# A change to a kernel

A Trainium2 kernel in raw Bass. Each change is traced through the code before it is run; then its result is given, and at the end why.

## The inputs

From the reference program:

~~~python
kernel_name = 'mk_adj_preln_d2_adj_r2_d2f1ac'
_drawn_inputs = setup_inputs
def setup_inputs(seed: int=0):
    np.random.seed(seed)
    _w = jnp.asarray
    def _rec_inputs():
        import jax
        import jax.numpy as jnp
        _gk = jax.random.key(seed)
        x = -0.000929 + 1 * jax.random.normal(jax.random.fold_in(_gk, 1), (8192, 128), jnp.float32)
        _a = jax.random.bernoulli(jax.random.fold_in(_gk, 2), 0.000976562, (8192, 8192))
        adj = _a.astype(jnp.int32)
        return (x, adj)
    x, adj = _rec_inputs()
    def _L0_gnn_setup():
        import jax, jax.numpy as jnp
        import numpy as np
        N = 4096
        D_IN = 128
        D_OUT = 128
        ALPHA = 0.2
        NEG = -9000000000000000.0
        key = jax.random.key(seed)
        k1, k2, k3, k4 = jax.random.split(key, 4)
        input = jax.random.normal(k1, (N, D_IN), dtype=jnp.float32)
        adj = jax.random.randint(k2, (N, N), 0, 2, dtype=jnp.int32)
        lim_w = 1.414 * np.sqrt(6.0 / (D_IN + D_OUT))
        W = jax.random.uniform(k3, (D_IN, D_OUT), jnp.float32, -lim_w, lim_w)
        lim_a = 1.414 * np.sqrt(6.0 / (2 * D_OUT + 1))
        a = jax.random.uniform(k4, (2 * D_OUT, 1), jnp.float32, -lim_a, lim_a)
        return {'input': input, 'adj': adj, 'W': W, 'a': a}
    _L0_gnn_all = _L0_gnn_setup()
    _L0_gnn_in = {k: v for k, v in _L0_gnn_all.items() if k in ('W', 'a')}
    del _L0_gnn_all
    def _L1_gnn_setup():
        import jax, jax.numpy as jnp
        import numpy as np
        N = 4096
        IN_F = 128
        OUT_F = 128
        ALPHA = 0.2
        NEG_INF = -9000000000000000.0
        key = jax.random.key(seed)
        k1, k2, k3, k4 = jax.random.split(key, 4)
        h = jax.random.normal(k1, (N, IN_F), dtype=jnp.float32)
        adj = jax.random.randint(k2, (N, N), 0, 2, dtype=jnp.int32)
        W = jax.random.normal(k3, (IN_F, OUT_F), dtype=jnp.float32) * (1.0 / np.sqrt(IN_F))
        limit = 1.414 * np.sqrt(6.0 / (2 * OUT_F + 1))
        a = jax.random.uniform(k4, (2 * OUT_F, 1), dtype=jnp.float32, minval=-limit, maxval=limit)
        return {'h': h, 'adj': adj, 'W': W, 'a': a}
    _L1_gnn_all = _L1_gnn_setup()
    _L1_gnn_in = {k: v for k, v in _L1_gnn_all.items() if k in ('W', 'a')}
    del _L1_gnn_all
    return {'x': x, 'adj': adj, 'L0_gnn_W': _L0_gnn_in['W'], 'L0_gnn_a': _L0_gnn_in['a'], 'L1_gnn_W': _L1_gnn_in['W'], 'L1_gnn_a': _L1_gnn_in['a']}
def setup_inputs(seed=0):
    import zlib
    import numpy as np
    out = dict(_drawn_inputs(seed))
    spreads = {}
    factors = {}
    for name, (base, spread) in spreads.items():
        noise = np.random.default_rng([zlib.crc32(name.encode()), seed]).standard_normal(out[name].shape)
        drawn = base * np.exp(spread * noise) if base else spread * noise
        out[name] = jnp.asarray(drawn.astype(out[name].dtype))
    for name, factor in factors.items():
        out[name] = (out[name] * factor).astype(out[name].dtype)
    return out
~~~

## The kernel

This version passes the check below. Parts that the changes do not touch are left out, as marked.

~~~python
from contextlib import ExitStack, contextmanager
import concourse.bass as bass
from concourse import mybir
P = 128
ALPHA = 0.2
NEG = -9000000000000000.0
EPS = 1e-5
ALU = mybir.AluOpType
ACT = mybir.ActivationFunctionType
F32 = mybir.dt.float32
BF16 = mybir.dt.bfloat16
I32 = mybir.dt.int32
U32 = mybir.dt.uint32
AX_X = mybir.AxisListType.X
D = 128
S2, S1 = D, D + 1
AUG = D + 2
ONE = D + 2
ROW = D + 4
CAND = 8
SLOTS = 32
DEG, OWN = SLOTS, SLOTS + 1
OWN_X = SLOTS + 4
OWN_S1 = OWN_X + D
REC = OWN_X + ROW
CW = 2048
BW = 512
BANKS = 2
W4 = 4
GROUPS = 4
LAG = 4
LOW = 256
def weights_stage(nc, const, W_dram, a_dram):
    L = len(W_dram)
    ident, waug = const["ident"], const["waug"]
    with ExitStack() as ctx:
# ... lines 37 to 43 left out
        turned = signal(nc, const, "w_turned")
        kept = signal(nc, const, "wt_kept")
        scored = signal(nc, const, "wa_scored")
        done = signal(nc, const, "waug_done")
# ... lines 48 to 55 left out
        def _(pool):
            nc.gpsimd.memset(ident[:], 0.0).then_inc(blank, 1)
            pool.wait_ge(blank, 1)
            nc.gpsimd.affine_select(out=ident[:], in_=ident[:], compare_op=ALU.not_equal, fill=1.0,
                                    base=0, pattern=[[-1, P]], channel_multiplier=1).then_inc(drawn, 1)
# ... lines 61 to 86 left out
def node_transform(nc, const, layer, x_dram, table, self_rows, s2_line, only_if=None):
    N = x_dram.shape[0]
    tag = "" if only_if is None else "again"
    Q = 4
    STEPS = N // (Q * P)
    x_v = x_dram.rearrange("(s q p) d -> s p q d", q=Q, p=P)
    t_v = table.rearrange("(s q p) d -> s p q d", q=Q, p=P)
    self_v = self_rows.rearrange("(s q p) d -> s p q d", q=Q, p=P)
    mean_wh = const["mean_wh"]
    ident, waug, eps = const["ident"], const["waug"], const["eps"]
    with ExitStack() as ctx:
        def sb(name, shape):
            return ctx.enter_context(nc.sbuf_tensor(f"{name}{tag}{layer}", shape, F32))
        def sem(name):
            return signal(nc, const, f"{name}{tag}{layer}")
        x_in = sb("x_in", [P, 2, Q, ROW])
# ... lines 103 to 112 left out
        ps_h = [ctx.enter_context(nc.psum_tensor(f"ps_h{b}_{tag}{layer}", [P, Q, P], F32)) for b in range(2)]
        ps_w = [ctx.enter_context(nc.psum_tensor(f"ps_w{b}_{tag}{layer}", [P, Q, 256], F32)) for b in range(2)]
        summed = sem("h_summed")
# ... lines 116 to 120 left out
        x_loaded = [sem(f"x_loaded{b}_") for b in range(2)]
# ... lines 122 to 125 left out
        stat = sem("stat")
        aggr = sem("aggr")
        rooted = sem("rooted")
        inverted = sem("inverted")
        normed = sem("normed")
        turned = sem("turned")
# ... lines 132 to 134 left out
        padded = sem("padded")
# ... lines 136 to 223 left out
def dense_attention(nc, const, layer, table, s2_line, adj, x_dram, dst, only_if=None):
    N = x_dram.shape[0]
    NB = N // P
    CW = 2048
    NCH = N // CW
# ... lines 229 to 232 left out
    ident = const["ident"]
    x_v = x_dram.rearrange("(t p) d -> t p d", p=P)
# ... lines 235 to 237 left out
    with ExitStack() as ctx:
        def sb(name, shape, dt=F32):
            return ctx.enter_context(nc.sbuf_tensor(f"{name}{layer}", shape, dt))
# ... lines 241 to 251 left out
        x_in = sb("d_x", [P, D])
        rden = sb("d_rden", [P, 1])
        o = sb("d_o", [P, D])
        low = sb("d_low", [P, D])
        ex = sb("d_ex", [P, D])
        res = sb("d_res", [P, D])
        fin = sb("d_fin", [P, D])
        ps_t = [ctx.enter_context(nc.psum_tensor(f"d_pst{b}_{layer}", [P, KQ, P], F32)) for b in range(2)]
        ps_o = ctx.enter_context(nc.psum_tensor(f"d_pso_{layer}", [P, ONE + 1], F32))
# ... lines 261 to 263 left out
        x_loaded = sem("d_x_loaded")
        x_free = sem("d_x_free")
        step = sem("d_step")
# ... lines 267 to 269 left out
        turned = sem("d_turned")
        kept = sem("d_kept")
        summed = sem("d_summed")
        o_step = sem("d_o_step")
        low_ready = sem("d_low_ready")
        ex_ready = sem("d_ex_ready")
        fin_ready = sem("d_fin_ready")
# ... lines 277 to 371 left out
def constants_stage(nc, const, N):
    NT = N // P
    GT = NT // GROUPS
    s = signals(nc, "const", ["c_blank", "c_drawn", "c_numbered", "c_moved"])
    blank, drawn, numbered, moved = s["c_blank"], s["c_drawn"], s["c_numbered"], s["c_moved"]
    col, lift, ones_bf, after = const["col"], const["lift"], const["ones_bf"], const["after"]
    with ExitStack() as ctx:
# ... lines 379 to 392 left out
        def _(pool):
# ... lines 394 to 396 left out
            nc.gpsimd.iota(col[0:1, :], [[0, N // LOW], [1, LOW]], base=0, channel_multiplier=0,
                           allow_small_or_imprecise_dtypes=True).then_inc(drawn, 1)
            nc.gpsimd.affine_select(out=lift[:], in_=lift[:], compare_op=ALU.not_equal, fill=float(N),
                                    base=0, pattern=[[-1, P]], channel_multiplier=1).then_inc(drawn, 1)
            nc.gpsimd.affine_select(out=after[:], in_=ones_bf[:], compare_op=ALU.is_ge, fill=0.0,
                                    base=0, pattern=[[-1, P]], channel_multiplier=1).then_inc(drawn, 1)
            nc.gpsimd.iota(const["falling"][:], [[-1, SLOTS]], base=SLOTS - 1, channel_multiplier=0,
                           allow_small_or_imprecise_dtypes=True).then_inc(drawn, 1)
            nc.gpsimd.iota(const["slot"][:], [[1, SLOTS]], base=0, channel_multiplier=0,
                           allow_small_or_imprecise_dtypes=True).then_inc(drawn, 1)
            nc.gpsimd.iota(const["first_row"][:], [[P, GT]], base=0, channel_multiplier=0,
                           allow_small_or_imprecise_dtypes=True).then_inc(drawn, 1)
        @block.sync
        def _(sp):
            sp.wait_ge(numbered, 1)
            sp.wait_ge(blank, 3)
            sp.dma_start(col[1:2, :], col_high[:]).then_inc(moved, 16)
            sp.wait_ge(moved, 16)
    finish(nc, s)
def pipeline_stage(nc, const, stage, x, adj, table, self_rows, records, out, scan=None, transform=False,
                   order=None, attend=None, lin=None, close=False):
    N = adj.shape[0]
    NT = N // P
    GT = NT // GROUPS
    NCH = N // CW
    BPC = CW // BW
    HPC = BPC // BANKS
    HALVES = N // BW // BANKS
    NBLK = N // BW
    ROUNDS = SLOTS // CAND
    OPS = 2 * ROUNDS + 1
# ... lines 428 to 433 stand in the diff
    A0, ASKIP = attend[1] if attend else (0, 0)
    AN = attend[2] if attend else 0
    M0, MSKIP = lin[0:2] if lin else (0, 0)
    MN = lin[2] if lin else 0
    ident, waug, eps, slot = const["ident"], const["waug"], const["eps"], const["slot"]
    mean_wh = const["mean_wh"]
    keys, crowded, cand = const["keys"], const["crowded"], const["cand"]
    rec, rec_all, near = const["rec"], const["rec_all"], const["near"]
    rec_f, all_f = rec[:].bitcast(F32), rec_all[:].bitcast(F32)
    count_of, head, taken_of = const["count_of"], const["head"], const["taken_of"]
    ps_keys, ps_o, ps_lin, ps_h = const["ps_keys"], const["ps_o"], const["ps_lin"], const["ps_h"]
    adj_in, edge, lin_rows = const["adj_in"], const["edge"], const["lin_rows"]
    mv_all, rstd_all, h_sums = const["mv_all"], const["rstd_all"], const["h_sums"]
    adj_v = adj.rearrange("(t p) (c w) -> t c p w", p=P, w=CW)
# ... lines 448 to 461 stand in the diff
        names += ["l_rooted", "l_inverted", "l_normed", "l_named", "l_turned", "l_relued", "l_multiplied", "l_ready"]
    if transform or close:
# ... lines 464 to 467 left out
    S = lambda n: s[n]
    with ExitStack() as ctx:
        def sb(name, shape, dt=F32):
            return ctx.enter_context(nc.sbuf_tensor(f"{name}_{stage}", shape, dt))
        if scan is not None:
            rest = sb("rest", [P, 2, NBLK * CAND])
            top = sb("top", [P, SLOTS])
        if transform:
            x_in = sb("x_in", [P, 2, Q, ROW])
# ... lines 477 to 483 left out
            x_v = x.rearrange("(s q p) d -> s p q d", q=Q, p=P)
            t_v = table[0].rearrange("(s q p) d -> s p q d", q=Q, p=P)
            self_v = self_rows.rearrange("(s q p) d -> s p q d", q=Q, p=P)
        if order is not None:
# ... lines 488 to 498 left out
        if attend:
            idx = [sb(f"idx{b}", [P, SLOTS], U32) for b in range(2)]
# ... lines 501 to 514 stand in the diff
            ex = sb("ex", [P, D])
# ... lines 516 to 521 stand in the diff
            std_all = sb("std_all", [P, MN])
            x_hat1 = sb("x_hat1", [P, 2, D])
            h_t1 = sb("h_t1", [P, D])
        if transform or close:
# ... lines 526 to 530 left out
        FIRST = max(2, LAG if order is not None else 0, ASKIP + 2 if attend else 0, MSKIP + 2 if lin else 0)
        LAST = min([STEPS] + [AN] * (attend is not None) + [MN] * (lin is not None)) - 2
        def steps(engine, body):
# ... lines 534 to 542 left out
            for i in range(hi, STEPS // 2):
                pair(i, 2 * i)
        def attends(at):
            return attend is not None and ASKIP <= at < AN
        def lins(at):
            return lin is not None and MSKIP <= at < MN
        @block.sync
        def _(sp):
            if order is not None:
                sp.dma_start(rec_f[:, :, OWN_X:REC], by_tile(self_rows)[:, order * GT:(order + 1) * GT, :]).then_inc(S("own_loaded"), 16)
            def near_is_there(step, b):
                got = sp.value_load(taken_of[0:1, bass.ds(step + A0, 1)], min_val=16, max_val=16 * SLOTS * NT)
                sp.wait_ge(S(f"gathered{b}"), got)
                sp.sem_inc(S("near_ready"), 1)
            def adj_chunks(step, chunks):
# ... lines 558 to 569 stand in the diff
                    return
                adj_chunks(step, range(NCH - 1))
# ... lines 572 to 579 stand in the diff
        @block.gpsimd
# ... lines 581 to 595 stand in the diff
                pool.wait_ge(S("own_loaded"), 16)
                pool.wait_ge(S("ids_drawn"), 1)
                for t in range(GT):
                    pool.indirect_dma_start(records, bass.IndirectOffsetOnAxis(ap=rank_i[:, t:t + 1], axis=0),
                                            rec[:, t, :], None, bounds_check=N - 1, oob_is_err=False).then_inc(S("rec_scattered"), 16)
            def load_records():
                pool.wait_ge(S("counts_ready"), 1)
                pool.wait_ge(S("rec_scattered"), 16 * GT)
                pool.dma_start(rec_all[:, order * GT:(order + 1) * GT, :],
                               by_tile(records)[:, order * GT:(order + 1) * GT, :]).then_inc(S("rec_loaded"), 16)
            def gather(step, i, b):
                here = step - ASKIP
                count = pool.value_load(count_of[0:1, bass.ds(step + A0, 1)], min_val=0, max_val=SLOTS)
                pool.wait_ge(S("idx_ready"), here + 1)
                pool.nop(nofuse=True)
                pool.wait_ge(S("parts_ready"), here + 1)
                pool.nop(nofuse=True)
                def one(k):
                    pool.indirect_dma_start(near[b][:, k, :], None, table[layer], bass.IndirectOffsetOnAxis(ap=idx[b][:, k:k + 1], axis=0),
                                            bounds_check=N - 1, oob_is_err=False).then_inc(S(f"gathered{b}"), 16)
                def slots_from(k):
                    with pool.If(count > k):
# ... lines 618 to 620 left out
                for k in range(W4):
                    one(k)
                yield
                slots_from(W4)
            def scatter(step, i, b, skip):
                here = step - skip
# ... lines 627 to 675 left out
        def _(dve):
# ... lines 677 to 679 left out
            def listing(n, step, b):
# ... lines 681 to 683 left out
                if n == 0:
                    dve.wait_ge(S("picked"), 2 + HALVES * step)
                    nc.vector.reduce_max(crowded[:, bass.ds(step, 1)], cand[:, b, :, CAND - 1], AX_X).then_inc(S("listed"), 1)
                elif n == OPS - 1:
                    dve.wait_ge(S("listed"), at)
                    nc.vector.tensor_copy(keys[:, bass.ds(step, 1), :].rearrange("p o k -> p (o k)"), top[:]).then_inc(S("listed"), 1)
# ... lines 690 to 698 left out
            def transforming(n, step, i, b):
                if n in (0, 1):
                    if n == 0:
                        dve.wait_ge(S(f"x_loaded{b}"), 16 * i + 16)
                    for q in (2 * n, 2 * n + 1):
                        nc.vector.bn_stats(stats[:, q, :], x_in[:, b, q, 0:D]).then_inc(S("stat"), 1)
                elif n in (2, 3):
                    dve.wait_ge(S("stat"), Q * step + 2 * (n - 1))
                    dve.nop(nofuse=True)
                    for q in (2 * n - 4, 2 * n - 3):
                        nc.vector.bn_aggr(mv[:, q, :], stats[:, q, :]).then_inc(S("aggr"), 1)
                elif n == 6:
                    dve.wait_ge(S("rooted"), step + 1)
                    nc.vector.reciprocal(rstd[:], std[:]).then_inc(S("inverted"), 1)
                elif n in (7, 8):
                    dve.wait_ge(S("inverted"), step + 1)
                    dve.wait_ge(S("turned"), step + 1)
                    for q in (2 * n - 14, 2 * n - 13):
                        op = nc.vector.tensor_scalar(x_hat[:, q, :], x_in[:, b, q, 0:D], mv[:, q, 0:1], rstd[:, q:q + 1],
# ... lines 718 to 724 stand in the diff
                a = step + A0
                deg = all_f[:, bass.ds(a, 1), DEG:DEG + 1].rearrange("p o d -> p (o d)")
                own_s1 = all_f[:, bass.ds(a, 1), OWN_S1:OWN_S1 + 1].rearrange("p o d -> p (o d)")
                own_x = all_f[:, bass.ds(a, 1), OWN_X:OWN_X + D].rearrange("p o d -> p (o d)")
                if n == 0:
                    dve.wait_ge(S("near_ready"), here + 1)
                    nc.vector.tensor_scalar(e[:], near[b][:, :, S2], own_s1, None, ALU.add).then_inc(S("step"), 1)
                    nc.vector.tensor_scalar(pen[:], slot[:], deg, BIG, ALU.is_lt, ALU.mult).then_inc(S("step"), 1)
                elif n == 1:
                    dve.wait_ge(S("step"), done + 1)
                    nc.vector.scalar_tensor_tensor(e[:], e[:], ALPHA, e[:], ALU.mult, ALU.max).then_inc(S("step"), 1)
                elif n == 2:
                    dve.wait_ge(S("step"), done + 3)
                    nc.vector.scalar_tensor_tensor(e[:], pen[:], NEG, e[:], ALU.add, ALU.min).then_inc(S("step"), 1)
                elif n == 3:
# ... lines 740 to 782 stand in the diff
                nc.vector.tensor_copy(idx[b][:], rec_all[:].bitcast(U32)[:, bass.ds(step + A0, 1), 0:SLOTS].rearrange("p o k -> p (o k)")).then_inc(S("idx_ready"), 1)
# ... lines 784 to 790 stand in the diff
                    mean = mv_all[:, bass.ds(m, 1), 0:1].rearrange("p o d -> p (o d)")
                    nc.vector.tensor_copy(out_idx[:, b:b + 1], rec_all[:].bitcast(U32)[:, bass.ds(m, 1), OWN:OWN + 1].rearrange("p o d -> p (o d)")).then_inc(S("l_named"), 1)
                    nc.vector.tensor_scalar(x_hat1[:, b, :], own_x, mean, rstd_all[:, bass.ds(m, 1)], ALU.subtract, ALU.mult).then_inc(S("l_normed"), 1)
            def order_rows():
# ... lines 795 to 804 left out
                nc.vector.tensor_tensor(member[:], const["falling"][:].unsqueeze(2).to_broadcast([P, SLOTS, GT]),
                                        bounded[:].unsqueeze(1).to_broadcast([P, SLOTS, GT]), ALU.is_equal).then_inc(S("member_ready"), 1)
                link(nc.vector.scalar_tensor_tensor(far[:], valid[:], -FAR, got, ALU.mult, ALU.add))
                link(nc.vector.tensor_scalar(rec[:, :, 0:SLOTS], far[:], FAR - N, None, ALU.add))
# ... lines 809 to 811 left out
                link(nc.vector.tensor_tensor_scan(upto[:], one[:].to_broadcast([P, SLOTS * GT]), ps_lin[:, 1, :SLOTS * GT], 0.0, ALU.mult, ALU.add))
                link(nc.vector.tensor_tensor(upto_own[:], upto[:], ps_lin[:, 0, :SLOTS * GT], ALU.subtract))
                link(nc.vector.tensor_tensor(upto_own[:], upto_own[:], member[:].rearrange("p c t -> p (c t)"), ALU.mult))
                link(nc.vector.reduce_sum(rank[:], upto_own[:].rearrange("p (c t) -> p t c", t=GT), AX_X))
                nc.vector.tensor_scalar(rank_i[:], rank[:], float(order * GT * P), None, ALU.add).then_inc(S("ranked"), 1)
                link(nc.vector.tensor_tensor(above[:], upto[0:1, :].rearrange("p (c t) -> p t c", t=GT)[:, GT - 1:GT, 0:SLOTS - 1].to_broadcast([1, GT, SLOTS - 1]),
                                             const["first_row"][:].unsqueeze(2).to_broadcast([1, GT, SLOTS - 1]), ALU.is_gt))
                mine = head[0:1, order * GT:(order + 1) * GT]
                link(nc.vector.reduce_sum(mine, above[:], AX_X))
                link(nc.vector.tensor_scalar(mine, mine, float(W4), None, ALU.max))
                link(nc.vector.tensor_copy(count_of[0:1, order * GT:(order + 1) * GT], mine))
                dve.sem_inc(S("counts_ready"), 1)
# ... lines 824 to 827 left out
            def take():
# ... lines 829 to 833 left out
                for b in range(2):
                    nc.vector.tensor_tensor_scan(taken_sum[0:1, b:n:2], const["one"][0:1, :].to_broadcast([1, n // 2]),
                                                 taken[0:1, b:n:2], 0.0, ALU.mult, ALU.add).then_inc(ts, 1)
                dve.wait_ge(ts, 3)
                nc.vector.tensor_copy(taken_of[0:1, lo:hi], taken_sum[0:1, 0:n]).then_inc(S("taken_ready"), 1)
            if transform:
                nc.vector.memset(rows[:], 1.0).then_inc(S("padded"), 1)
                nc.vector.memset(x_in[:, :, :, D:ROW], 0.0).then_inc(S("padded"), 1)
            if attend and not ASKIP:
                for b in range(2):
                    indices(b, b, None)
            if order is not None:
                order_rows()
            if attend:
                take()
            if lin:
                dve.wait_ge(S("l_rooted"), 1)
                nc.vector.reciprocal(rstd_all[:, M0 + MSKIP:M0 + MN], std_all[:, MSKIP:MN]).then_inc(S("l_inverted"), 1)
                dve.wait_ge(S("l_inverted"), 1)
            def body(step, i, b, at):
                for n in range(17):
                    if scan is not None and n < NBLK:
                        if n % BANKS == 0:
                            h = n // BANKS
                            dve.wait_ge(S("keyed"), HALVES * step + h + 1)
# ... lines 859 to 861 left out
                            op.then_inc(S("picked"), 1)
                    if scan is not None and n < OPS:
# ... lines 864 to 869 stand in the diff
                        indices(step + 2, b, at)
# ... lines 871 to 876 stand in the diff
            if transform or close:
                dve.wait_ge(S("relued" if transform else "l_relued"), GT if transform else MN - MSKIP + 1)
                width = GT if transform else NT
# ... lines 880 to 883 left out
                nc.vector.tensor_scalar(mean_wh[:], ps_o[:, 0:D], 1.0 / N, None, ALU.mult).then_inc(S("mean_ready"), 1)
            if close:
                nc.vector.reduce_max(flag[:], const["over"][:], AX_X).then_inc(S("flagged"), 1)
                dve.wait_ge(S("flags_summed"), 1)
# ... lines 888 to 893 stand in the diff
                act.sem_inc(S("edge_ready"), NCH)
            def sign(step, c):
                act.wait_ge(S(f"adj_loaded{c}"), 16 * step + 16)
                nc.scalar.activation(edge[:, c, :], adj_in[:, c, :], ACT.Sign).then_inc(S("edge_ready"), 1)
# ... lines 898 to 908 stand in the diff
                        act.wait_ge(S("keyed"), HALVES * step + HPC * (c + 1))
                        sign(step + 1, c)
                here = step - ASKIP
                there = step - MSKIP
                a, m = step + A0, step + M0
                if attends(at):
                    act.wait_ge(S("max_ready"), here + 1)
                    nc.scalar.activation(p_all[:], e[:], ACT.Exp, bias=neg_max[:, 0:1]).then_inc(S("exp_ready"), 1)
                if transform:
                    act.wait_ge(S("aggr"), Q * step + Q)
# ... lines 919 to 924 stand in the diff
                    def weigh(k):
                        for j in range(k, k + W4):
                            nc.scalar.activation(parts[:, j, :], near[b][:, j, 0:D], ACT.Copy, scale=p[:, j:j + 1])
                        if k + W4 < SLOTS:
# ... lines 929 to 947 stand in the diff
                if NCH > 3:
                    next_sign(3)
                if lins(at):
                    act.wait_ge(S("l_multiplied"), there + 2)
                    act.wait_ge(S("out_free"), there + 1)
                    nc.scalar.activation(lin_rows[:, b, 0:AUG], ps_lin[:, 1, 0:AUG], ACT.Copy).then_inc(S("l_ready"), 1)
                    nc.scalar.activation(all_f[:, bass.ds(m, 1), OWN_S1:OWN_S1 + 1].rearrange("p o d -> p (o d)"),
                                         ps_lin[:, 1, S1:S1 + 1], ACT.Copy).then_inc(S("l_ready"), 1)
                if transform:
                    wide = ps_lin[:].rearrange("p a (h w) -> p (a h) w", w=256)
                    act.wait_ge(S("multiplied"), step + 1)
                    act.wait_ge(S("row_free"), step + 1)
# ... lines 960 to 965 stand in the diff
                flat = member[:].rearrange("p c t -> p (c t)")
                pe.wait_ge(S("member_ready"), 1)
# ... lines 968 to 976 stand in the diff
                pe.sem_inc(S("turned"), 1)
            if lin:
# ... lines 979 to 989 stand in the diff
                        pe.wait_ge(S("picked"), HALVES * step + h + 1)
                        for w in range(BANKS):
# ... lines 992 to 994 left out
                        if h % HPC == 0:
                            pe.wait_ge(S("edge_ready"), NCH + NCH * step + c + 1)
# ... lines 997 to 1001 left out
                    if transform and h == 5 * HALVES // 8:
                        pe.wait_ge(S("normed"), step + 1)
# ... lines 1004 to 1021 stand in the diff
                if transform:
                    pe.wait_ge(S("relued"), step + 1)
                    wide = ps_lin[:].rearrange("p a (h w) -> p (a h) w", w=256)
                    for q in range(Q):
                        op = nc.tensor.matmul(wide[:, q, 0:AUG], h_t[:, q, :], waug[:, 0, :], start=True, stop=True)
                    op.then_inc(S("multiplied"), 1)
                if lins(at):
# ... lines 1029 to 1034 stand in the diff
            if close:
                pe.wait_ge(S("flagged"), 1)
                nc.tensor.matmul(ps_h[0:1, 0:1], flag[:], const["one"][:], start=True, stop=True).then_inc(S("flags_summed"), 1)
    finish(nc, s)
def gat_kernel(nc, x, adj, W0, a0, W1, a1, out):
    N = x.shape[0]
    NT = N // P
    GT = NT // GROUPS
# ... lines 1043 to 1047 left out
    with ExitStack() as ctx:
        def sb(name, shape, dt=F32):
            return ctx.enter_context(nc.sbuf_tensor(name, shape, dt))
        const = {
            "ident": sb("ident", [P, P]),
            "waug": sb("waug", [P, 2, AUG]),
            "eps": sb("eps", [P, 1]),
            "mean_wh": sb("mean_wh", [P, D]),
# ... lines 1056 to 1060 left out
        with ExitStack() as fast:
            def fb(name, shape, dt=F32):
                const[name] = fast.enter_context(nc.sbuf_tensor(name, shape, dt))
            def bank(name, shape):
                return fast.enter_context(nc.psum_tensor(name, shape, F32))
# ... lines 1066 to 1096 left out
            for g in range(1, GROUPS):
                first = (g - 1) * GT - LAG
                stage(f"s{g}", scan=g, order=g - 1,
                      attend=(0, (first, LAG if g == 1 else 0), GT),
# ... lines 1101 to 1129 left out
~~~

## The check

Each version is built for the chip and then run in the instruction-level simulator with its race detector on. The run must end, and the outputs must be finite and agree with the reference within bounds. A version can fail by a data race, a semaphore race, a deadlock, NaN or inf, wrong values, a read of memory that it has not written, or a refusal by the build. The simulator fills memory that was never written with NaN and refuses most reads of bytes that still belong to an earlier tile. The race detector takes semaphore waits and drains, with what follows from them, as order. Queue order serves between TensorE's matmuls and transposes, except in the row-tile case below; on another engine it does not order a compute instruction's write after an earlier compute instruction's read, whatever the distance. It also counts as data races, when nothing orders them, two engines on one PSUM bank and 32-partition quadrant, reads included; two matmuls from different row tiles of one tiling mode into one bank and quadrant; and two Pool instructions in which different Q7 cores both read or both write the same 16 partitions, the cores being counted from each operand's start partition. A wait on an engine's compute instruction covers its earlier compute instructions. Most reads of SBUF or PSUM bytes last written under another tensor's name are refused, padding included.

## Change 1, to the kernel above

~~~diff
--- before.py
+++ after.py
@@ -428,6 +428,7 @@
     BIG = -2.0 * NEG
     FAR = float(1 << 20)
     Q = 4
+    TURNS = 4
     STEPS = max(c for c in (GT if scan is not None or transform else 0,
                             attend[2] if attend else 0, lin[2] if lin else 0))
     layer = attend[0] if attend else 0
@@ -448,14 +449,14 @@
     by_tile = lambda ap: ap.rearrange("(t p) d -> p t d", p=P)
     names = ([f"adj_loaded{c}" for c in range(NCH)] + ["edge_ready", "keyed", "picked", "listed"] if scan is not None else [])
     if transform:
-        names += ["x_loaded0", "x_loaded1", "padded", "x_free", "stat", "aggr", "rooted", "inverted", "normed", "turned",
+        names += ["x_loaded0", "x_loaded1", "padded", "stat", "aggr", "rooted", "inverted", "normed", "turned",
                   "relued", "multiplied", "row_ready", "row_free", "stored0", "stored1"]
     if order is not None:
         names += ["own_loaded", "ids_drawn", "o_step", "member_ready", "counted", "ranked", "rec_scattered",
                   "rec_loaded", "counts_ready"]
     if attend:
         names += ["gathered0", "gathered1", "near_ready", "idx_ready", "step", "max_ready", "exp_ready", "p_ready",
-                  "parts_ready", "summed", "o_ready", "low_ready", "ex_ready", "fin_ready", "taken_ready", "taken_step"]
+                  "parts_ready", "summed", "o_ready", "low_ready", "ex_ready", "fin_ready", "fin_step", "taken_ready", "taken_step"]
     if lin or (attend and layer == 1):
         names += ["out_scattered0", "out_scattered1", "out_free"]
     if lin:
@@ -501,14 +502,14 @@
             taken = sb("taken", [1, NT])
             taken_sum = sb("taken_sum", [1, NT])
             pen = sb("pen", [P, SLOTS])
-            alone = sb("alone", [P, 1])
+            alone = sb("alone", [P, 2])
             base = sb("base", [P, D])
             e = sb("e", [P, SLOTS])
             neg_max = sb("neg_max", [P, 1])
             p_all = sb("p_all", [P, SLOTS])
             p = sb("p", [P, SLOTS])
             den = sb("den", [P, 1])
-            rden = sb("rden", [P, 1])
+            rden = sb("rden", [P, 2])
             parts = sb("parts", [P, SLOTS, D])
             o = sb("o", [P, D])
             low = sb("low", [P, D])
@@ -516,6 +517,7 @@
             res = sb("res", [P, D])
             fin = sb("fin", [P, 2, D])
             st = sb("st", [P, 6])
+            mv1 = sb("mv1", [P, 2])
         if lin or attend:
             out_idx = sb("out_idx", [P, 2], U32)
         if lin:
@@ -558,12 +560,9 @@
                 for c in chunks:
                     sp.wait_ge(S("edge_ready"), NCH * step + c + 1)
                     sp.dma_start(adj_in[:, c, :], adj_v[bass.ds(step + scan * GT, 1), c].rearrange("o p w -> (o p) w")).then_inc(S(f"adj_loaded{c}"), 16)
-            if transform:
-                sp.wait_ge(S("padded"), 2)
             def body(step, i, b, at):
-                if transform:
-                    sp.wait_ge(S("x_free"), step + 1)
-                    sp.dma_start(x_in[:, b, :, 0:D], x_v[bass.ds(step, 1)].rearrange("o p q d -> (o p) q d")).then_inc(S(f"x_loaded{b}"), 16)
+                if attends(at) and at == ASKIP:
+                    sp.wait_ge(S("taken_ready"), 1)
                 if scan is None:
                     if attends(at):
                         near_is_there(step, b)
@@ -572,8 +571,6 @@
                 if attends(at - 1):
                     near_is_there(step - 1, 1 - b)
                 adj_chunks(step, range(NCH - 1, NCH))
-            if attend:
-                sp.wait_ge(S("taken_ready"), 1)
             steps(sp, body)
             if scan is not None and attend:
                 near_is_there(STEPS - 1, 1)
@@ -581,15 +578,19 @@
         def _(pool):
             if transform:
                 pool.wait_ge(S("padded"), 2)
-                pool.sem_inc(S("x_free"), 2)
                 pool.sem_inc(S("row_free"), 2)
+                def load_x(step, b):
+                    pool.dma_start(x_in[:, b, :, 0:D], x_v[bass.ds(step, 1)].rearrange("o p q d -> (o p) q d")).then_inc(S(f"x_loaded{b}"), 16)
+                for b in range(2):
+                    load_x(b, b)
                 def body(step, i, b, at):
                     pool.wait_ge(S("row_ready"), 2 * step + 2)
                     pool.dma_start(t_v[bass.ds(step, 1)].rearrange("o p q d -> (o p) q d"), rows[:, b]).then_inc(S(f"stored{b}"), 16)
                     pool.dma_start(self_v[bass.ds(step, 1)].rearrange("o p q d -> (o p) q d"), x_in[:, b]).then_inc(S(f"stored{b}"), 16)
                     pool.wait_ge(S(f"stored{b}"), 32 * i + 32)
-                    pool.sem_inc(S("x_free"), 1)
                     pool.sem_inc(S("row_free"), 1)
+                    if at + 2 < GT:
+                        load_x(step + 2, b)
                 steps(pool, body)
             def order_records():
                 pool.wait_ge(S("ranked"), 1)
@@ -718,7 +719,8 @@
                                                      ALU.subtract, ALU.mult)
                     if n == 8:
                         op.then_inc(S("normed"), 1)
-            OWN_STEPS = 10 if layer == 0 else 8
+            OWN_STEPS = 7
+            FIN_STEPS = 4 if layer == 0 else 1
             def attending(n, step, i, b, at):
                 here = step - ASKIP
                 done = OWN_STEPS * here
@@ -740,43 +742,51 @@
                     dve.wait_ge(S("step"), done + 4)
                     nc.vector.tensor_reduce(neg_max[:], e[:], AX_X, ALU.max, negate=True).then_inc(S("max_ready"), 1)
                 elif n == 4:
-                    nc.vector.tensor_scalar(alone[:], deg, 0.0, None, ALU.is_equal).then_inc(S("step"), 1)
+                    nc.vector.tensor_scalar(alone[:, b:b + 1], deg, 0.0, None, ALU.is_equal).then_inc(S("step"), 1)
                 elif n == 5:
                     dve.wait_ge(S("exp_ready"), here + 1)
                     dve.wait_ge(S("step"), done + 5)
                     nc.vector.scalar_tensor_tensor(p[:], slot[:], deg, p_all[:], ALU.is_lt, ALU.mult, accum_out=den[:]).then_inc(S("p_ready"), 1)
                 elif n == 6:
                     dve.wait_ge(S("p_ready"), here + 1)
-                    nc.vector.tensor_scalar(den[:], den[:], alone[:, 0:1], None, ALU.add).then_inc(S("step"), 1)
+                    nc.vector.tensor_scalar(den[:], den[:], alone[:, b:b + 1], None, ALU.add).then_inc(S("step"), 1)
                 elif n == 7:
                     dve.wait_ge(S("step"), done + 6)
-                    nc.vector.reciprocal(rden[:], den[:]).then_inc(S("step"), 1)
+                    nc.vector.reciprocal(rden[:, b:b + 1], den[:]).then_inc(S("step"), 1)
                 elif n == 10:
                     if at + 2 < AN:
                         indices(step + 2, b, at)
-                elif n == 12:
+            def finishing(n, step, b):
+                here = step - ASKIP
+                done = FIN_STEPS * here
+                a = step + A0
+                own_x = all_f[:, bass.ds(a, 1), OWN_X:OWN_X + D].rearrange("p o d -> p (o d)")
+                if n == 8:
                     dve.wait_ge(S("summed"), here + 2)
-                    dve.wait_ge(S("step"), done + 7)
-                    nc.vector.tensor_scalar(o[:], ps_o[:, 0:D], rden[:, 0:1], None, ALU.mult).then_inc(S("o_ready"), 1)
-                elif n == 13:
+                    dve.wait_ge(S("step"), OWN_STEPS * (here + 1))
+                    nc.vector.tensor_scalar(o[:], ps_o[:, 0:D], rden[:, b:b + 1], None, ALU.mult).then_inc(S("o_ready"), 1)
+                elif n == 9:
                     dve.wait_ge(S("o_ready"), here + 2)
                     if layer == 1:
                         dve.wait_ge(S("out_free"), here + 1)
                         nc.vector.tensor_copy(out_idx[:, b:b + 1], rec_all[:].bitcast(U32)[:, bass.ds(a, 1), OWN:OWN + 1].rearrange("p o d -> p (o d)")).then_inc(S("fin_ready"), 1)
-                    nc.vector.scalar_tensor_tensor(res[:], o[:], 0.0, own_x, ALU.max, ALU.add).then_inc(S("step"), 1)
-                elif n == 14:
+                    nc.vector.scalar_tensor_tensor(res[:], o[:], 0.0, own_x, ALU.max, ALU.add).then_inc(S("fin_step"), 1)
+                elif n == 12:
                     dve.wait_ge(S("ex_ready"), here + 1)
-                    dve.wait_ge(S("step"), done + 8)
+                    dve.wait_ge(S("fin_step"), done + 1)
                     dst = fin[:, b, :] if layer == 1 else own_x
                     nc.vector.scalar_tensor_tensor(dst, ex[:], -1.0, res[:], ALU.add, ALU.add).then_inc(S("fin_ready"), 1)
-                elif n == 15 and layer == 0:
+                elif n == 13 and layer == 0:
                     dve.wait_ge(S("fin_ready"), here + 1)
                     dve.nop(nofuse=True)
-                    nc.vector.bn_stats(st[:], own_x).then_inc(S("step"), 1)
-                elif n == 16 and layer == 0:
-                    dve.wait_ge(S("step"), done + 9)
+                    nc.vector.bn_stats(st[:], own_x).then_inc(S("fin_step"), 1)
+                elif n == 14 and layer == 0:
+                    dve.wait_ge(S("fin_step"), done + 2)
                     dve.nop(nofuse=True)
-                    nc.vector.bn_aggr(mv_all[:, bass.ds(a, 1), :].rearrange("p o d -> p (o d)"), st[:]).then_inc(S("step"), 1)
+                    nc.vector.bn_aggr(mv1[:], st[:]).then_inc(S("fin_step"), 1)
+                elif n == 15 and layer == 0:
+                    dve.wait_ge(S("fin_step"), done + 3)
+                    nc.vector.tensor_copy(mv_all[:, bass.ds(a, 1), :].rearrange("p o d -> p (o d)"), mv1[:]).then_inc(S("fin_step"), 1)
             def indices(step, b, at):
                 if order is not None and at is not None and at + 2 == LAG:
                     dve.wait_ge(S("rec_loaded"), 16)
@@ -784,7 +794,7 @@
             def normalizing(n, step, b):
                 here = step - MSKIP
                 m = step + M0
-                if n == 8:
+                if n == 1:
                     dve.wait_ge(S("l_turned"), here + 1)
                     dve.wait_ge(S("out_free"), here + 1)
                     own_x = all_f[:, bass.ds(m, 1), OWN_X:OWN_X + D].rearrange("p o d -> p (o d)")
@@ -864,6 +874,8 @@
                         listing(n, step, 1 - b)
                     if transform:
                         transforming(n, step, i, b)
+                    if attends(at - 1):
+                        finishing(n, step - 1, 1 - b)
                     if attends(at):
                         attending(n, step, i, b, at)
                     elif n == 10 and attend and ASKIP <= at + 2 < AN:
@@ -871,6 +883,9 @@
                     if lins(at):
                         normalizing(n, step, b)
             steps(dve, body)
+            if attends(STEPS - 1):
+                for n in range(8, 16):
+                    finishing(n, STEPS - 1, 1)
             if scan is not None:
                 for n in range(OPS):
                     listing(n, STEPS, 1)
@@ -888,6 +903,8 @@
                 nc.vector.tensor_copy(const["overflow"][:], ps_h[0:1, 0:1]).then_inc(S("overflow_ready"), 1)
         @block.scalar
         def _(act):
+            if attend:
+                act.sem_inc(S("parts_ready"), 2)
             if lin:
                 nc.scalar.activation(std_all[:, MSKIP:MN], mv_all[:, M0 + MSKIP:M0 + MN, 1], ACT.Sqrt, bias=eps[:, 0:1]).then_inc(S("l_rooted"), 1)
             if scan is not None:
@@ -898,11 +915,11 @@
             if scan is not None:
                 for c in range(NCH):
                     sign(0, c)
-            if attend:
-                act.wait_ge(S("taken_ready"), 1)
-                if order is not None:
-                    act.wait_ge(S("counts_ready"), 1)
-                act.sem_inc(S("parts_ready"), 2)
+            def grow(here):
+                act.wait_ge(S("o_ready"), here + 2)
+                nc.scalar.activation(low[:], o[:], ACT.Relu, scale=-1.0).then_inc(S("low_ready"), 1)
+                act.wait_ge(S("low_ready"), here + 1)
+                nc.scalar.activation(ex[:], low[:], ACT.Exp, scale=-1.0).then_inc(S("ex_ready"), 1)
             def body(step, i, b, at):
                 def next_sign(c):
                     if scan is not None and at + 1 < GT:
@@ -919,6 +936,8 @@
                     nc.scalar.activation(std[:], mv[:, :, 1], ACT.Sqrt, bias=eps[:, 0:1]).then_inc(S("rooted"), 1)
                 next_sign(0)
                 if attends(at):
+                    if order is not None and at == LAG:
+                        act.wait_ge(S("counts_ready"), 1)
                     count = act.value_load(count_of[0:1, bass.ds(a, 1)], min_val=0, max_val=SLOTS)
                     act.wait_ge(S("p_ready"), here + 1)
                     act.wait_ge(S("summed"), here + 1)
@@ -929,19 +948,16 @@
                             with act.If(count > k + W4):
                                 weigh(k + W4)
                     weigh(0)
-                    nc.scalar.activation(base[:], mean_wh[:], ACT.Copy, scale=alone[:, 0:1]).then_inc(S("parts_ready"), 1)
+                    nc.scalar.activation(base[:], mean_wh[:], ACT.Copy, scale=alone[:, b:b + 1]).then_inc(S("parts_ready"), 1)
+                if attends(at - 1):
+                    grow(here - 1)
                 next_sign(1)
-                if attends(at):
-                    act.wait_ge(S("o_ready"), here + 2)
-                    nc.scalar.activation(low[:], o[:], ACT.Relu, scale=-1.0).then_inc(S("low_ready"), 1)
-                    act.wait_ge(S("low_ready"), here + 1)
-                    nc.scalar.activation(ex[:], low[:], ACT.Exp, scale=-1.0).then_inc(S("ex_ready"), 1)
-                if NCH > 2:
-                    next_sign(2)
                 if lins(at):
                     act.wait_ge(S("l_turned"), there + 3)
                     act.wait_ge(S("l_multiplied"), there + 1)
                     nc.scalar.activation(h_t1[:], ps_lin[:, 0, 0:D], ACT.Relu, accum_out=h_sums[:, bass.ds(m, 1)]).then_inc(S("l_relued"), 1)
+                if NCH > 2:
+                    next_sign(2)
                 if transform:
                     act.wait_ge(S("turned"), step + 2)
                     nc.scalar.activation(h_t[:], ps_h[:].rearrange("p (q n) -> p q n", q=Q), ACT.Relu, accum_out=h_sums[:, bass.ds(step, 1)]).then_inc(S("relued"), 1)
@@ -960,6 +976,8 @@
                     nc.scalar.activation(rows[:, b, :, 0:AUG], wide[:, :, 0:AUG], ACT.Copy).then_inc(S("row_ready"), 1)
                     nc.scalar.activation(x_in[:, b, :, D:D + 1], wide[:, :, S1:S1 + 1], ACT.Copy).then_inc(S("row_ready"), 1)
             steps(act, body)
+            if attends(STEPS - 1):
+                grow(STEPS - 1 - ASKIP)
         @block.tensor
         def _(pe):
             if order is not None:
@@ -968,9 +986,6 @@
                 nc.tensor.matmul(ps_lin[:, 0, :SLOTS * GT], const["after"][:], flat, start=True, stop=True)
                 nc.tensor.matmul(ps_lin[:, 1, :SLOTS * GT], const["ones_bf"][:], flat, start=True, stop=True).then_inc(S("counted"), 1)
             if attend:
-                pe.wait_ge(S("taken_ready"), 1)
-                if order is not None:
-                    pe.wait_ge(S("counts_ready"), 1)
                 pe.sem_inc(S("summed"), 1)
                 pe.sem_inc(S("o_ready"), 1)
             if transform:
@@ -979,11 +994,31 @@
                 pe.sem_inc(S("l_turned"), 2)
                 pe.sem_inc(S("l_multiplied"), 1)
                 pe.sem_inc(S("l_relued"), 1)
+            def count_at(step, at):
+                if order is not None and at == LAG:
+                    pe.wait_ge(S("counts_ready"), 1)
+                return pe.value_load(count_of[0:1, bass.ds(step + A0, 1)], min_val=0, max_val=SLOTS)
+            def add(turn, count, here):
+                def group(k, end):
+                    for j in range(k, k + W4):
+                        nc.tensor.matmul(ps_o[:, 0:D], ident[:], parts[:, j, :], start=j == 0, stop=False)
+                    if k + W4 < end:
+                        with pe.If(count > k + W4):
+                            group(k + W4, end)
+                if turn == 0:
+                    pe.wait_ge(S("parts_ready"), here + 3)
+                    pe.wait_ge(S("o_ready"), here + 1)
+                    group(0, W4)
+                else:
+                    with pe.If(count > turn * W4):
+                        group(turn * W4, SLOTS if turn == TURNS - 1 else (turn + 1) * W4)
+                if turn == TURNS - 1:
+                    nc.tensor.matmul(ps_o[:, 0:D], ident[:], base[:], start=False, stop=True).then_inc(S("summed"), 1)
             def body(step, i, b, at):
                 here = step - ASKIP
                 there = step - MSKIP
-                if attends(at):
-                    count = pe.value_load(count_of[0:1, bass.ds(step + A0, 1)], min_val=0, max_val=SLOTS)
+                if attends(at - 1):
+                    count = count_at(step - 1, at - 1)
                 for h in range(HALVES):
                     c = h // HPC
                     if scan is not None:
@@ -1004,18 +1039,9 @@
                         for q in range(Q):
                             op = nc.tensor.transpose(ps_h[:, q * P:(q + 1) * P], x_hat[:, q, :], ident[:])
                         op.then_inc(S("turned"), 1)
-                    if attends(at) and h == 5 * HALVES // 8:
-                        pe.wait_ge(S("parts_ready"), here + 3)
-                        pe.wait_ge(S("o_ready"), here + 1)
-                        def add(k):
-                            for j in range(k, k + W4):
-                                nc.tensor.matmul(ps_o[:, 0:D], ident[:], parts[:, j, :], start=j == 0, stop=False)
-                            if k + W4 < SLOTS:
-                                with pe.If(count > k + W4):
-                                    add(k + W4)
-                        add(0)
-                        nc.tensor.matmul(ps_o[:, 0:D], ident[:], base[:], start=False, stop=True).then_inc(S("summed"), 1)
-                    if lins(at) and h == 6 * HALVES // 8:
+                    if attends(at - 1) and h < TURNS:
+                        add(h, count, here - 1)
+                    if lins(at) and h == HALVES // 2:
                         pe.wait_ge(S("l_normed"), there + 1)
                         pe.wait_ge(S("l_relued"), there + 1)
                         nc.tensor.transpose(ps_lin[:, 0, 0:D], x_hat1[:, b, :], ident[:]).then_inc(S("l_turned"), 1)
@@ -1029,6 +1055,10 @@
                     pe.wait_ge(S("l_relued"), there + 2)
                     nc.tensor.matmul(ps_lin[:, 1, 0:AUG], h_t1[:], waug[:, 1, :], start=True, stop=True).then_inc(S("l_multiplied"), 1)
             steps(pe, body)
+            if attends(STEPS - 1):
+                count = count_at(STEPS - 1, STEPS - 1)
+                for turn in range(TURNS):
+                    add(turn, count, STEPS - 1 - ASKIP)
             if transform or close:
                 pe.wait_ge(S("h_widened"), 1)
                 nc.tensor.matmul(ps_o[:, 0:D], h_sum_wide[:], waug[:, 0 if transform else 1, 0:D], start=True, stop=True).then_inc(S("averaged"), 1)
~~~

### Trace

1. Hunks in order.
 - Constants: `TURNS = 4`.
 - Names: `x_free` goes, `fin_step` comes.
 - SBUF: `alone` and `rden` become [P, 2]; `mv1` is new.
 - SP: the x loads go; the `taken_ready` wait moves to `at == ASKIP`.
 - Pool: `load_x` into `x_in[:, b]`, two steps ahead.
 - DVE: `OWN_STEPS = 7` and `FIN_STEPS` 4 or 1. `finishing` for step-1 runs at n = 8..15 of the next body. `normalizing` moves from n = 8 to n = 1. A tail is added.
 - ACT: initial `parts_ready` inc without waits; `grow(here - 1)`; lin relu before `next_sign(2)`; a tail.
 - PE: `add` split over h = 0..3 for step-1, into `ps_o`; lin transpose at h = 4; a tail.

2. Sizes: N = 8192, NT = 64, GT = 16, NCH = 4, HALVES = 8, HPC = 2. The SBUF tensors grow by 16 bytes per partition, which needs no sum. `h < TURNS` lies inside 8 halves, so all four turns run.

3. x loading. `load_x(0,0)` and `load_x(1,1)` follow the `padded` wait. In body s, Pool waits `row_ready` 2s+2 and `stored{b}` 32i+32, then loads s+2. Could DVE still be reading `x_in[b]`? Its last read feeds `normed`, then `turned`, `relued`, `multiplied` and `row_ready`, so the chain covers it. At 14 and 15, `at + 2 < GT` is false. `x_loaded{b}` reaches 16(i+1), as DVE expects. Sixteen loads serve sixteen steps.

4. Counters on `step`: n0 gives 2, and n1, n2, n4, n6, n7 give 1 each, total 7. The waits done+1, +3, +4, +5, +6 fit. At n8 the finish of here waits 7(here+1), which includes its reciprocal. `fin_step` in layer 0: res, stats, aggr, copy = 4, with waits done+1, +2, +3; in layer 1 it is 1 of 1. All agree.

5. Single buffers now crossed by the next step. Is `den` overwritten at n5 of s+1 while the reciprocal of s reads it? The wait `done + 5` there needs every `step` increment issued so far, the reciprocal's among them. Is `p` overwritten while ACT weighs s? n5 waits for `exp_ready` of s+1, and that Exp stands after weigh(s) on ACT; a wait on an engine's compute instruction covers its earlier compute instructions. `p_all`: ACT waited for `p_ready` of s before the next Exp. `neg_max` and `e`: `exp_ready` of s was waited for at n5.

6. `alone[b]` is rewritten at n4 of s+2. Its ACT reader, `base`, ends in `parts_ready`. PE waits for that before `summed`, and DVE waits for `summed` at n8 of s+1. `rden[b]` is rewritten at n7 of s+2; its reader incremented `o_ready`, waited for at n9 of s+1. The two slots are needed, since n7 of s+1 precedes the n8 that uses the rden of s.

7. `o`, `low`, `ex`, `res`. The o of s comes after `ex_ready` of s-1 was waited for, so ACT's read of o is over. ACT writes `low` after `o_ready` of s, which follows that same `ex_ready`; the earlier read of `low` is covered. `ex` is overwritten after DVE's n12 read, because the `o_ready` increment of s comes later on DVE. Is `res` safe in layer 1, with no n13 wait? The following body's `step` waits cover the older n12. `st` is covered by `fin_step` at n15. `mv1` is written at n14, and its earlier copy is covered by the `step` waits of the body between.

8. Semaphore arithmetic, first trips. `summed` starts at 1, `o_ready` at 1, `parts_ready` at 2. For here = 0: weigh waits summed 1; parts_ready becomes 3. In the next body PE turn 0 waits 3 and o_ready 1, and turn 3 makes summed 2. DVE n8 waits 2 and makes o_ready 2, and grow(0) waits 2. For here = 1: weigh waits summed 2. At here = 7: PE waits 10 and 8, summed becomes 9, o_ready 9. The mixed incrementers of `o_ready` are ordered: DVE's first comes after PE's `summed` increments.

9. PE groups. Turn 0 adds j = 0..3 with start at j = 0; turn 1 adds 4..7 if count > 4; turn 2 adds 8..11; turn 3 nests from 12 to 32, then adds base with stop. No slot repeats. Key matmuls run between turns. A start there would clear bits only in its own bank, and `ps_o` is a separate PSUM tensor from `ps_keys`, `ps_h` and `ps_lin`. Their allocation lines are left out; the sliced sizes fit separate banks.

10. `count_of` before `counts_ready`. FIRST is 4 when order is given and ASKIP and MSKIP are 0, so step 4 may be in the dynamic loop, whose `at` is left out. Could the wait be missed? ACT has by then waited for `max_ready`, and PE, with a scan, for `picked`, both from DVE instructions after `order_rows` wrote `count_of`; without a scan PE has waited for `parts_ready`, which ACT gives after its `max_ready` wait. The read is ordered either way. Steps 0..3 read tiles of an earlier stage.

11. Cycle test, body s with scan. PE h = 0 wants weigh(s-1), which needs summed of s-2, made in PE body s-1. ACT weigh(s) wants PE h = 3 of s, which needs picks up to half 1 and edges signed in ACT body s-1. DVE n8 wants that h = 3, and DVE has already made picks n = 0..7. grow(s-1) then wants n8, and n12 wants grow. The rooted activation stands before weigh. DVE n0 wants `near_ready` of s, which SP gives after the first three adjacency chunks of s+1; these need signs from ACT body s-1. SP's `taken_ready` at ASKIP depends on `order_rows`; `own_loaded`, which `order_records` needs, is issued earlier. No cycle.

12. Lin. x_hat1 at n1 waits `l_turned` there+1, the transpose of there-2. PE h = 4 waits `l_normed`. ACT's relu waits that transpose, then signs chunk 2, whose keys are at h = 5. All forward. `std_all` is computed at the stage's head, so lin tiles come from an earlier stage, whose tail has finished them.

13. Pool in layer 1. Could `scatter` wait for `fin_ready` of s-1 before the rest of gather(s)? That would close a cycle, since fin of s-1 now comes after DVE n0 of s. The order of the Pool body is left out. `out_free` is waited at here+1, which would fit a two-slot scheme with a scatter lag of two, though its initial count is left out too. This stays open.

14. Tails. With AN = STEPS, DVE runs n = 8..15, PE four turns, ACT grow. If AN < STEPS, body AN handles it, being unrolled past LAST = AN-2. In a close stage PE writes `ps_o` after `h_widened`, which DVE can only give after any tail read of `ps_o`, if it stands in the printed order.

15. Weighing. The riskiest new access is `den` and `p` at n5 of the next step, closed by `step` at done+5 and `exp_ready` at here+1. The chief open risk is a hang through the unprinted Pool scatter order. The printed lines point to a pass.

Verdict before the run: it passes the check (chance of passing: 73 in 100).

### Result

The version passed the check.

## Why change 1 passed

A near version failed with a data race:

~~~text
RaceCondition: Single-core race (core 0)
WRITE(alone_drain) without proper synchronization with prior op READ(alone_drain) which is Activation instruction #1049, but this WRITE is only synchronized with Activation instructions through #1040.
Prior Instruction I-20930 : ACT Activation out=[dt.float32@base_drain_set:[[128, 128], [1, 128]]] in=[dt.float32@mean_wh_set:[[128, 128], [1, 128]], 0, dt.float32@alone_drain_set:[[1, 128], [1, 1]], 0] func=ActivationFunctionType.Copy  update:S[parts_ready_drain]++1
[cut]
~~~

From that version to this one:

~~~diff
--- before.py
+++ after.py
@@ -503,5 +503,5 @@
             taken_sum = sb("taken_sum", [1, NT])
             pen = sb("pen", [P, SLOTS])
-            alone = sb("alone", [P, 1])
+            alone = sb("alone", [P, 2])
             base = sb("base", [P, D])
             e = sb("e", [P, SLOTS])
@@ -743,5 +743,5 @@
                     nc.vector.tensor_reduce(neg_max[:], e[:], AX_X, ALU.max, negate=True).then_inc(S("max_ready"), 1)
                 elif n == 4:
-                    nc.vector.tensor_scalar(alone[:], deg, 0.0, None, ALU.is_equal).then_inc(S("step"), 1)
+                    nc.vector.tensor_scalar(alone[:, b:b + 1], deg, 0.0, None, ALU.is_equal).then_inc(S("step"), 1)
                 elif n == 5:
                     dve.wait_ge(S("exp_ready"), here + 1)
@@ -750,5 +750,5 @@
                 elif n == 6:
                     dve.wait_ge(S("p_ready"), here + 1)
-                    nc.vector.tensor_scalar(den[:], den[:], alone[:, 0:1], None, ALU.add).then_inc(S("step"), 1)
+                    nc.vector.tensor_scalar(den[:], den[:], alone[:, b:b + 1], None, ALU.add).then_inc(S("step"), 1)
                 elif n == 7:
                     dve.wait_ge(S("step"), done + 6)
@@ -949,5 +949,5 @@
                                 weigh(k + W4)
                     weigh(0)
-                    nc.scalar.activation(base[:], mean_wh[:], ACT.Copy, scale=alone[:, 0:1]).then_inc(S("parts_ready"), 1)
+                    nc.scalar.activation(base[:], mean_wh[:], ACT.Copy, scale=alone[:, b:b + 1]).then_inc(S("parts_ready"), 1)
                 if attends(at - 1):
                     grow(here - 1)
~~~

The place most easily broken is `alone`. ACT reads it in step s for `base` (`scale=alone[:, b:b + 1]`), and DVE rewrites it at n == 4 of a later step. In the kernel before the change, one column was enough: n == 12 of the same body waited for `summed` at `here + 2`. PE gives that only after waiting for `parts_ready`, which the `base` Copy increments. The change moves that wait to n == 8 of the next body, after n == 4 of that body.

With `alone` as [P, 1], the write for s+1 can therefore have no wait behind it that covers the Copy of s. In a stage without a scan this holds at the first attended step: no `grow` runs in that body, and the latest ACT increment DVE must have waited for is `exp_ready` of s, which precedes the weighing. In later bodies n == 12 waits for `ex_ready` of s-1, and ACT issues that Exp in `grow(here - 1)`, after the Copy of s, so the Copy is covered. With a scan, the `keyed` wait at n == 4 covers it too, through the sign of chunk 1. The message names this pair: WRITE(alone_drain) against READ(alone_drain), ACT #1049, the Copy into `base_drain`, with synchronization only through #1040. That #1040 is the Exp is likely.

With [P, 2], column b is rewritten at n == 4 of s+2. By then n == 8 of s+1 has waited for `summed`, hence for that Copy. The deciding rule, from the stated check and the message, is that a write after another engine's read needs a wait that covers the read. On a chip the early write could give `base` the next tile's flags (not run).

The trace in hindsight. The forecast was right. Step 6 decided it: it puts the rewrite of `alone[b]` at n4 of s+2 and the covering `summed` wait at n8 of s+1, which is the order the near version lacked. Step 15 ranked `den` and `p` as the riskiest access, whereas the near run shows how thin the margin on `alone` is. Step 13 left the Pool scatter order and the first count of `out_free` open; the pass settles that they do not hang in the simulator. Step 9's separate banks, step 10's dynamic `at` and step 14's close-stage order rested on left-out lines, and the pass removes these doubts for the check only.

To carry over. When a wait is moved from the end of one step into the next step, list every single-slot buffer whose cross-engine readers that wait used to cover. Check whether its next write now comes before the moved wait, as the write of `alone` at n == 4 does before n == 8.
